# A change to a kernel

A Trainium2 kernel in raw Bass. Each change is traced through the code before it is run; then its result is given, and at the end why.

## The inputs

From the reference program:

~~~python
kernel_name = 'mk_hybrid_d1_jaxref_r8_079c1e'
~~~

The reference program's inputs, by name, type and shape:

~~~text
L0_attn_a_x: float32 [16, 512, 128]
L0_attn_a_norm_w: float32 [128]
L0_attn_a_in_proj_w: float32 [512, 128]
L0_attn_a_conv_w: float32 [256, 4]
L0_attn_a_conv_b: float32 [256]
L0_attn_a_x_proj_w: float32 [40, 256]
L0_attn_a_dt_w: float32 [256, 8]
L0_attn_a_dt_b: float32 [256]
L0_attn_a_A_log: float32 [256, 16]
L0_attn_a_Dp: float32 [256]
L0_attn_a_out_proj_w: float32 [128, 256]
L0_attn_a_ff_w1: float32 [128, 128]
L0_attn_a_ff_b1: float32 [128]
L0_attn_a_ff_w2: float32 [128, 128]
L0_attn_a_ff_b2: float32 [128]
L0_attn_a_ff_ln_w: float32 [128]
L0_attn_a_ff_ln_b: float32 [128]
L0_attn_b_W_in: float32 [128, 128]
L0_attn_b_b_in: float32 [128]
L0_attn_b_B_mat: float32 [128, 16]
L0_attn_b_C_mat: float32 [16, 128]
L0_attn_b_W_B: float32 [128, 128]
L0_attn_b_b_B: float32 [128]
L0_attn_b_W_D: float32 [128, 128]
L0_attn_b_b_D: float32 [128]
L0_attn_b_W_out: float32 [128, 128]
L0_attn_b_b_out: float32 [128]
L0_attn_b_W_ig: float32 [128, 16]
L0_attn_b_b_ig: float32 [16]
L0_attn_b_W_fg: float32 [128, 16]
L0_attn_b_b_fg: float32 [16]
L0_attn_b_gamma: float32 [128]
L0_attn_b_beta: float32 [128]
L0_ffn_w_q: float32 [128, 1024]
L0_ffn_keys: float32 [8, 32, 2, 64]
L0_ffn_w_down: float32 [8192, 128]
L0_ffn_w_up: float32 [8192, 128]
~~~

## The kernel

This version passes the check below. Parts that the changes do not touch are left out, as marked.

~~~python
from contextlib import ExitStack
import concourse.bass as bass
from concourse import mybir
ALU = mybir.AluOpType
ACT = mybir.ActivationFunctionType
F32 = mybir.dt.float32
BF16 = mybir.dt.bfloat16
I32 = mybir.dt.int32
U32 = mybir.dt.uint32
AX_X = mybir.AxisListType.X
P = 128
NB, T = 16, 512
NT = T // P
DI = 256
NH = DI // P
NS = 16
NK = 4
DR = 8
HEADS, KEYS, DK = 8, 32, 64
GR = 2 * HEADS
SIM = GR * KEYS
EPS = 1e-5
EXP_AND_LN = "natural_log_exp_and_others"
GELU_AND_TANH = "gelu_and_others"
SILU = "silu_and_others"
SIGMOID = "sigmoid_and_others"
BC = 2 * NS
PART = (0, 64, 96)
DT0 = 32
IG, FG, BX = 0, 32, 64
NDA = 4
NBC = 3
NP = 4
NCR = 1
BUFFER = [n % NP for n in range(NS)]
HALF = NT // 2
SPREAD = [(0, 0)] + [x for n in range(NS) for x in ((0, n + 1), (1, n)) if x[1] < NS]
LEAD = 3
PRE, CORE, POST = "pre", "core", "post"
OFFSET = {PRE: 1, CORE: 0, POST: -1}
DEPTH = 4
LAST_ITERATION = NB - 1 + DEPTH
LOOP_FROM, LOOP_TO = 5, 15
TURN = 4 * NS
SLOTS = {
    "pe_turn_x": (PRE, (5,)),
    "pe_conv": (PRE, (14, 18, 21, 26)),
    "pe_xproj": (PRE, (32,)),
# ... lines 49 to 128 left out
LAST_SLOTS = {
# ... lines 130 to 188 left out
POOL_STATES = (1, 9, 11)
DVE_STATES = tuple(n for n in range(NS) if n not in POOL_STATES)
def offset(phase, slot):
    return OFFSET[phase] - slot // TURN
def due(stage, i, q, slot):
    phase, slots = SLOTS[stage]
    last = isinstance(i, int) and i >= NB and stage in LAST_SLOTS
    for k, own in enumerate(slots):
        new = LAST_SLOTS[stage][1][k] if last else own
        both = last and i == NB and new // TURN < own // TURN
        for x in (own, new) if both else (new,):
            o = offset(phase, x)
            assert -DEPTH <= o <= OFFSET[phase] and new // TURN <= own // TURN
            if x % TURN == slot and (not isinstance(i, int) or 0 <= i + o < NB):
                yield i + o, (q + o) % 2, k
def at(b, per, k=0):
    return b * per + (k + 1)
def later(b):
    return not (isinstance(b, int) and b == 0)
def second(b):
    return not (isinstance(b, int) and b < 2)
def phases(i):
    return {p for p, o in OFFSET.items() if p != POST and 0 <= i + o < NB}
def run_pipeline(eng, iteration):
    iteration(-1, 1, phases(-1))
    for i in range(LOOP_FROM):
        iteration(i, i % 2, phases(i))
    every = {PRE, CORE}
    with eng.Fori(LOOP_FROM, LOOP_TO - 1, 2) as i:
        iteration(i, LOOP_FROM % 2, every)
        iteration(i + 1, 1 - LOOP_FROM % 2, every)
    for i in range(LOOP_TO, LAST_ITERATION + 1):
        iteration(i, i % 2, phases(i))
def build(nc, A):
    with ExitStack() as ctx:
        def sb(name, shape, dt=F32):
            return ctx.enter_context(nc.sbuf_tensor(name, shape, dt))
        def sem(name):
            return ctx.enter_context(nc.semaphore(name))
        ident = sb("ident", [P, P])
        pick = sb("pick", [P, BC], BF16)
        w_taps = sb("w_taps", [P, NK, DI])
        w_res = sb("w_res", [P, DI])
        w_xproj = sb("w_xproj", [P, NH, P])
        w_dt = sb("w_dt", [P, DI])
        w_out = sb("w_out", [P, NH, P])
        w_ff1 = sb("w_ff1", [P, P])
        w_ff2 = sb("w_ff2", [P, P])
        w_xp = sb("w_xp", [P, P])
        w_gate = sb("w_gate", [P, P])
        w_c = sb("w_c", [P, P])
        w_d = sb("w_d", [P, P])
        w_y = sb("w_y", [P, P])
        w_sim = sb("w_sim", [P, SIM])
# ... lines 243 to 247 left out
        decay = sb("decay", [P, NH, NS])
        norm_w = sb("norm_w", [P, 1])
        conv_b = sb("conv_b", [P, NH])
        dt_b = sb("dt_b", [P, NH])
        d_skip = sb("d_skip", [P, NH])
        b_ff1 = sb("b_ff1", [P, 1])
        b_ff2 = sb("b_ff2", [P, 1])
        b_xp = sb("b_xp", [P, 1])
        b_y = sb("b_y", [P, 1])
        b_xpy = sb("b_xpy", [P, 1])
        b_d = sb("b_d", [P, 1])
        b_gate = sb("b_gate", [P, 1])
        b_wb = sb("b_wb", [P, 1])
        b_bx = sb("b_bx", [P, 1])
        b_mat = sb("b_mat", [P, NS])
        eps = sb("eps", [P, 1])
# ... lines 264 to 267 left out
        xrT = sb("xrT", [P, NK - 1 + T])
        ucs = [sb(f"ucs{q}", [P, 2 * NH, T]) for q in range(2)]
        dbl = sb("dbl", [P, T])
        split = [sb(f"split{q}", [P, T], BF16) for q in range(2)]
# ... lines 272 to 276 left out
        dA = sb("dA", [P, NDA, NH, T])
# ... lines 278 to 289 left out
        xpT, gates = (sb(n, [P, T]) for n in ("xpT", "gates"))
# ... lines 291 to 327 left out
        bcast = [ctx.enter_context(nc.psum_tensor(f"bcast{k}", [P, 1, T], F32)) for k in range(NBC)]
        ysum = ctx.enter_context(nc.psum_tensor("ysum", [P, NH, T], F32))
        bank = [ctx.enter_context(nc.psum_tensor(f"bank{k}", [P, T], F32)) for k in range(3)]
        weights_in = sem("weights_in")
        cleared = sem("cleared")
        made = sem("made")
        folded = sem("folded")
        x_loaded = sem("x_loaded")
# ... lines 336 to 339 left out
        p_scale = sem("p_scale")
# ... lines 341 to 410 left out
        wq_t = tmp1[0:DK, 0:GR * P].rearrange("c (g d) -> c g d", g=GR)
        key_t = tmp2[0:DK, 0:SIM].rearrange("c (g k) -> c g k", g=GR)
        in_t = tmp2[:, 512:1024]
        wb_t = tmp2[:, 1024:1024 + P]
        taps = tmp3[:, 0:NK * DI].rearrange("p (k d) -> p k d", k=NK)
        rank_i = e1.rows[:, 3, 0:2, :].rearrange("p a b -> p (a b)").bitcast(I32)
        def everywhere(row):
            return row.partition_broadcast(P)
        loads = [
            (in_t, A["in_proj_t"]), (wq_t, A["wq_t"]), (key_t, A["key_t"]), (wb_t, A["wb_t"]),
            (taps.rearrange("p k d -> p (k d)"), everywhere(A["taps"])),
            (ln_w[:], everywhere(A["ln_w"])), (ln_b[:], everywhere(A["ln_b"])),
            (gamma[:], everywhere(A["gamma"])), (beta[:], everywhere(A["beta"])),
            (w_out[:], A["out_t"]), (w_ff1[:], A["ff1_t"]),
            (w_ff2[:], A["ff2_t"]), (w_xp[:], A["W_in"]),
            (w_d[:], A["W_D"]),
            (w_y[:], A["W_out"]), (decay[:], A["A_log"]), (norm_w[:], A["norm_w"]),
            (conv_b[:], A["conv_b"]), (dt_b[:], A["dt_b"]), (d_skip[:], A["Dp"]), (b_ff1[:], A["b1"]),
            (b_ff2[:], A["b2"]), (b_xp[:], A["b_in"]), (b_y[:], A["b_out"]), (b_d[:], A["b_D"]),
            (b_wb[:], A["b_B"]), (b_mat[:], A["B_mat"]),
        ]
        padded_loads = [
            (w_xproj[:, :, DT0:DT0 + DR], A["xproj_t"][:, :, 0:DR]), (w_dt[DT0:DT0 + DR, :], A["dt_w_t"]),
            (w_gate[:, IG:IG + NS], A["W_ig"]), (w_gate[:, FG:FG + NS], A["W_fg"]),
            (w_c[IG:IG + NS, :], A["C_mat"]), (b_gate[IG:IG + NS, :], A["b_ig"]),
            (b_gate[FG:FG + NS, :], A["b_fg"]),
        ] + [(w_xproj[:, :, r:r + BC], A["xproj_t"][:, :, DR:DR + BC]) for r in PART]
        LOADS = len(loads) + len(padded_loads)
        with nc.Block() as setup:
            @setup.sync
            def _(sp):
                sp.dma_start(x_in[:], A["x"][0]).then_inc(x_loaded, 16)
                for dst, src in loads[0::2]:
                    sp.dma_start(dst, src).then_inc(weights_in, 16)
                sp.wait_ge(cleared, 1)
                for dst, src in padded_loads[0::2]:
                    sp.dma_start(dst, src).then_inc(weights_in, 16)
            @setup.gpsimd
            def _(pool):
                pool.memset(ident[:], 0.0).then_inc(made, 1)
                pool.wait_ge(made, 1)
                pool.affine_select(out=ident[:], in_=ident[:], compare_op=ALU.not_equal, fill=1.0, base=0,
                                   pattern=[[-1, P]], channel_multiplier=1).then_inc(made, 1)
                pool.iota(rank_i, pattern=[[0, GR], [-1, KEYS]], base=KEYS, channel_multiplier=0).then_inc(made, 1)
            @setup.vector
            def _(dve):
                for tile in (w_xproj, w_dt, w_gate, w_c, b_gate, gates, dA, xrT, split[0], split[1], dbl):
                    nc.vector.memset(tile[:], 0.0)
                nc.vector.memset(eps[:], EPS).then_inc(cleared, 1)
                dve.wait_ge(made, 3)
                nc.vector.tensor_copy(rank_rev[:], rank_i)
                dve.wait_ge(cleared, 1)
                nc.vector.tensor_tensor(pick[:], ident[:, 0:BC], ident[:, PART[1]:PART[1] + BC],
                                        ALU.add).then_inc(cleared, 1)
                dve.wait_ge(cleared, 2)
                nc.vector.tensor_tensor(pick[:], pick[:], ident[:, PART[2]:PART[2] + BC], ALU.add)
                dve.wait_ge(weights_in, 16 * LOADS)
                nc.vector.tensor_scalar(in_t, in_t, norm_w[:, 0:1], None, ALU.mult).then_inc(cleared, 1)
                dve.wait_ge(cleared, 3)
                nc.vector.tensor_copy(w_res[:], in_t[:, DI:2 * DI])
                for k in range(NK):
                    nc.vector.tensor_tensor(w_taps[:, k, :], in_t[:, 0:DI], taps[:, k, :], ALU.mult)
                nc.vector.tensor_tensor(b_xpy[:], b_xp[:], b_y[:], ALU.add)
                dve.wait_ge(folded, 1)
                nc.vector.tensor_copy(w_sim[:], bank[0][:])
                nc.vector.tensor_copy(w_gate[:, BX:BX + NS], bank[1][:, 0:NS])
                nc.vector.tensor_copy(b_bx[0:NS, :], bank[1][0:NS, NS:NS + 1]).then_inc(cleared, 1)
                dve.wait_ge(folded, 2)
                nc.vector.tensor_tensor(b_ff1[:], b_ff1[:], bank[2][:, 0:1], ALU.subtract)
                nc.vector.tensor_tensor(b_d[:], b_d[:], bank[2][:, 1:2], ALU.subtract)
                nc.vector.tensor_tensor(b_gate[0:FG + NS, :], b_gate[0:FG + NS, :], bank[2][0:FG + NS, 2:3], ALU.subtract)
                nc.vector.tensor_tensor(b_bx[0:NS, :], b_bx[0:NS, :], bank[2][BX:BX + NS, 2:3],
                                        ALU.subtract).then_inc(cleared, 1)
            @setup.scalar
            def _(act):
                for dst, src in loads[1::2]:
                    act.dma_start(dst, src).then_inc(weights_in, 16)
                act.wait_ge(cleared, 1)
                for dst, src in padded_loads[1::2]:
                    act.dma_start(dst, src).then_inc(weights_in, 16)
                act.wait_ge(weights_in, 16 * LOADS)
                nc.scalar.activation(decay[:], decay[:], ACT.Exp).then_inc(p_scale, 1)
                act.wait_ge(p_scale, 1)
                nc.scalar.mul(decay[:], decay[:], -1.0).then_inc(p_scale, 1)
            @setup.tensor
            def _(pe):
                pe.wait_ge(weights_in, 16 * LOADS)
                for g in range(GR):
                    nc.tensor.matmul(bank[0][:, g * KEYS:(g + 1) * KEYS], wq_t[:, g, :], key_t[:, g, :],
                                     start=True, stop=True, skip_group_check=True)
                nc.tensor.matmul(bank[1][:, 0:NS], wb_t, b_mat[:], start=True, stop=True, skip_group_check=True)
                nc.tensor.matmul(bank[1][0:NS, NS:NS + 1], b_mat[:], b_wb[:], start=True, stop=True,
                                 skip_group_check=True).then_inc(folded, 1)
                nc.tensor.matmul(bank[2][:, 0:1], w_ff1[:], b_ff2[:], start=True, stop=True, skip_group_check=True)
                nc.tensor.matmul(bank[2][:, 1:2], w_d[:], b_y[:], start=True, stop=True, skip_group_check=True)
                pe.wait_ge(cleared, 4)
                nc.tensor.matmul(bank[2][:, 2:3], w_gate[:], b_y[:], start=True, stop=True,
                                 skip_group_check=True).then_inc(folded, 1)
        P_SCALE0 = 2
        def multiplied(c, n):
            if n in POOL_STATES:
                return pool_read, at(c, len(POOL_STATES), POOL_STATES.index(n))
            return read_out, at(c, len(DVE_STATES), DVE_STATES.index(n))
        def spread_used(c, k):
            w, n = SPREAD[k]
            if w == 0:
                return fed, at(c, NS, n)
            if n in POOL_STATES:
                return c_kept, at(c, len(POOL_STATES), POOL_STATES.index(n))
            return multiplied(c, n)
        block = ctx.enter_context(nc.Block())
        @block.sync
        def _(sp):
            def iteration(i, q, has):
                b = {p: i + o for p, o in OFFSET.items()}
                if PRE in has:
                    n = b[PRE]
                    if later(n):
                        sp.wait_ge(p_normed, at(n - 1, 1))
                        sp.wait_ge(p_kept, at(n - 1, 1))
                    if later(n):
                        sp.dma_start(x_in[:], A["x"][n]).then_inc(x_loaded, 16)
                for slot in range(TURN):
                    for m, r, _ in due("sp_xres", i, q, slot):
                        if later(m):
                            sp.wait_ge(x1_done, at(m - 1, 1))
                        sp.dma_start(x_res[:].rearrange("p (a d) -> p a d", a=NT),
                                     A["x"][m]).then_inc(xres_loaded, 16)
                    for m, r, _ in due("sp_store", i, q, slot):
                        sp.wait_ge(e2.added, at(m, 2, 1))
                        sp.dma_start(A["y"][m], x3[r][:]).then_inc(stored, 16)
            run_pipeline(sp, iteration)
            sp.wait_ge(stored, 16 * NB)
        @block.tensor
        def _(pe):
            busy, half_done = {}, set()
            def claim(k, i):
                assert k not in half_done
                if k in busy:
                    s, per, nth, off = busy[k]
                    pe.wait_ge(s, at(i + off, per, nth))
            def fill(k, i, m, stage, step, s, per, nth=0):
                phase, slots = SLOTS[stage]
                busy[k] = (s, per, nth, m - i if isinstance(i, int) else offset(phase, slots[step]))
            def turn(k, src, s):
                for t in range(NT):
                    mm = nc.tensor.transpose(bank[k][:, t * P:(t + 1) * P], src[:, t, :], ident[:])
                mm.then_inc(s, 1)
            def experts_sim(e, k, i, m, stage, t):
                claim(k, i)
                if t == 0:
                    pe.wait_ge(e.turned_sb, at(m, 1))
                nc.tensor.matmul(bank[k][:], e.xnT[:, t * P:(t + 1) * P], w_sim[:], start=True,
                                 stop=True).then_inc(e.sim, 1)
                fill(k, i, m, stage, t, e.masked, NT, t)
            def experts_sum(e, k, i, m, stage, half, residual):
# ... lines 567 to 571 left out
                else:
                    pe.wait_ge(e.added, at(m, 2, 0))
                nc.tensor.matmul(total, ident[:], residual[:, tiles, :], start=True, stop=False,
                                 skip_group_check=True)
                pe.wait_ge(e.scaled, at(m, NT, (half + 1) * HALF - 1))
                for h in range(HEADS):
                    mm = nc.tensor.matmul(total, ident[:], e.rows[:, tiles, h, P:2 * P], start=False,
                                          stop=(h == HEADS - 1), skip_group_check=True)
                mm.then_inc(e.summed, 1)
                if half == 1:
                    half_done.remove(k)
                    fill(k, i, m, stage, half, e.added, 2, 1)
            def iteration(i, q, has):
                for k in busy:
                    s, per, nth, off = busy[k]
                    busy[k] = (s, per, nth, off - 1)
                b = {p: i + o for p, o in OFFSET.items()}
                def spread(c, part, k):
                    w, n = SPREAD[k]
                    if k == 0:
                        pe.wait_ge(split_done, at(c, 1))
                    if k >= NBC:
                        pe.wait_ge(*spread_used(c, k - NBC))
                    elif later(c):
                        pe.wait_ge(*spread_used(c - 1, max(x for x in range(2 * NS) if x % NBC == k)))
                    r = w * NS + n
                    nc.tensor.matmul(bcast[k % NBC][:, 0, :], pick[:, r:r + 1].to_broadcast([P, P]), part[:],
                                     start=True, stop=True).then_inc((b_spread, c_spread)[w], 1)
                for slot in range(TURN):
                    n, part = divmod(slot, TURN // NS)
# ... lines 602 to 615 left out
                    for m, r, _ in due("pe_skip", i, q, slot):
                        pe.wait_ge(skip_scaled, at(m, 1))
                        for j in range(NH):
                            nc.tensor.matmul(ysum[:, j, :], ident[:], ucs[r][:, j, :], start=False, stop=False)
                    for m, r, k in due("pe_sim_e2", i, q, slot):
                        experts_sim(e2, 0, i, m, "pe_sim_e2", k)
                    for m, r, _ in due("pe_turn_x", i, q, slot):
                        claim(0, i)
                        pe.wait_ge(p_normed, at(m, 1))
                        turn(0, xr, p_turned)
                        fill(0, i, m, "pe_turn_x", 0, p_turned_sb, 1)
                    for m, r, k in due("pe_conv", i, q, slot):
                        claim(0, i)
                        if k == 0:
                            pe.wait_ge(p_turned_sb, at(m, 1))
                        if k < NH:
                            for tap in range(NK):
                                mm = nc.tensor.matmul(bank[0][:], w_taps[:, tap, k * P:(k + 1) * P],
# ... lines 634 to 639 left out
                    for m, r, _ in due("pe_xproj", i, q, slot):
                        claim(0, i)
                        pe.wait_ge(silu_done, at(m, 1))
                        for j in range(NH):
                            mm = nc.tensor.matmul(bank[0][:], w_xproj[:, j, :], ucs[r][:, j, :],
# ... lines 645 to 647 left out
                    for m, r, k in due("pe_dt", i, q, slot):
                        claim(0, i)
                        if k == 0:
                            pe.wait_ge(dbl_sb, at(m, 1))
                        nc.tensor.matmul(bank[0][:], w_dt[:, k * P:(k + 1) * P], dbl[:], start=True,
                                         stop=True).then_inc(dt_mm, 1)
                        fill(0, i, m, "pe_dt", k, dt_sb, NH, k)
                    for m, r, _ in due("pe_turn_e2", i, q, slot):
                        claim(0, i)
                        pe.wait_ge(e2.normed, at(m, 1))
                        turn(0, e2.xn, e2.turned)
                        fill(0, i, m, "pe_turn_e2", 0, e2.turned_sb, 1)
                    if PRE in has and slot == TURN - 1:
                        for k in range(1, NBC):
                            spread(b[PRE], split[1 - q], k)
                    for m, r, _ in due("pe_out", i, q, slot):
                        claim(1, i)
                        pe.wait_ge(y_gated, at(m, 1))
                        pe.wait_ge(p_kept, at(m, 1))
                        for j in range(NH):
                            nc.tensor.matmul(bank[1][:], w_out[:, j, :], ucs[r][:, j, :], start=(j == 0),
# ... lines 669 to 735 left out
        def _(act):
            table = [None]
            def needs(name):
                if table[0] != name:
                    act.preload_act_table_set(name)
                    table[0] = name
            def inverse_root(var, ln, out, logged, ln_at, done):
                nc.scalar.activation(ln[:], var, ACT.Ln, bias=eps[:, 0:1]).then_inc(logged, 1)
                act.wait_ge(logged, ln_at)
                nc.scalar.activation(out[:], ln[:], ACT.Exp, scale=-0.5).then_inc(done, 1)
            def normalise(dst, src, scale, offset, s):
                for t in range(NT):
                    op = nc.scalar.activation(dst[:, t, :], src[:, t, :], ACT.Identity, scale=scale[:, t:t + 1],
                                              bias=offset[:, t:t + 1])
                op.then_inc(s, 1)
            def tokens(k):
                return bank[k][:].rearrange("p (t d) -> p t d", t=NT)
            def experts_rstd(e, m):
                needs(EXP_AND_LN)
                act.wait_ge(e.stats, at(m, 2, 1))
                inverse_root(e.mv[:, :, 1], e.ln, e.rs, e.logged, at(m, 1), e.rstd)
            def experts_turned(e, k, m):
                act.wait_ge(e.turned, at(m, 1))
                nc.scalar.activation(e.xnT[:], bank[k][:], ACT.Copy).then_inc(e.turned_sb, 1)
            def experts_gelu(e, m, half):
                tiles = slice(half * HALF, (half + 1) * HALF)
                needs(GELU_AND_TANH)
                act.wait_ge(e.dotted, at(m, NT, (half + 1) * HALF - 1))
                nc.scalar.activation(e.act[:, tiles, :], e.dot[:, tiles, :], ACT.Gelu).then_inc(e.gelu, 1)
            def experts_out(e, k, dst, m, half):
                tiles = slice(half * HALF, (half + 1) * HALF)
                act.wait_ge(e.summed, at(m, 2, half))
                nc.scalar.activation(dst[:, tiles, :], tokens(k)[:, tiles, :], ACT.Copy).then_inc(e.added, 1)
            def experts_scale(e, m, t):
                if t % HALF == 0:
                    act.wait_ge(e.weighed, at(m, 2, t // HALF))
                for h in range(HEADS):
                    row = e.rows[:, t, h, P:2 * P]
                    op = nc.scalar.activation(row, row, ACT.Copy, scale=e.coef[:, t, h:h + 1])
                op.then_inc(e.scaled, 1)
            def iteration(i, q, has):
                b = {p: i + o for p, o in OFFSET.items()}
                def decays_of(n):
                    c = b[CORE]
                    needs(EXP_AND_LN)
                    if n == 0:
                        act.wait_ge(delta_done, at(c, 1))
                    if n >= NDA:
                        act.wait_ge(scanned, at(c, NS, n - NDA))
                    elif later(c):
                        act.wait_ge(scanned, at(c - 1, NS, NS + n - NDA))
                    for j in range(NH):
                        op = nc.scalar.activation(dA[:, n % NDA, j, 1:T], delta[q][:, j, 1:T], ACT.Exp,
                                                  scale=decay[:, j, n:n + 1])
                    op.then_inc(decays, 1)
                for slot in range(TURN):
                    n, part = divmod(slot, TURN // NS)
                    if CORE in has and part == 0:
                        for k in range(LEAD + 1) if n == 0 else [n + LEAD] if n + LEAD < NS else []:
                            decays_of(k)
                        if n in POOL_STATES:
# ... lines 797 to 800 left out
                            elif later(c):
                                act.wait_ge(pool_read, at(c - 1, len(POOL_STATES), len(POOL_STATES) + k - NCR))
                            nc.scalar.activation(c_row[:, k % NCR, :], bcast[SPREAD.index((1, n)) % NBC][:, 0, :],
                                                 ACT.Copy).then_inc(c_kept, 1)
# ... lines 805 to 809 left out
                        needs(EXP_AND_LN)
                        act.wait_ge(p_square, at(m, 2, 1))
                        inverse_root(m20[:], ln0, rr0, p_logged, at(m, 2, 1), p_rstd)
                    for m, r, _ in due("act_out", i, q, slot):
                        act.wait_ge(a_out, at(m, 1))
                        if later(m):
                            act.wait_ge(x1_done, at(m - 1, 1))
                        nc.scalar.activation(outT[:], bank[1][:], ACT.Identity,
                                             bias=b_ff2[:, 0:1]).then_inc(a_out_sb, 1)
                    for m, r, _ in due("act_tanh", i, q, slot):
                        needs(GELU_AND_TANH)
                        act.wait_ge(b_y_mm, at(m, 1))
                        nc.scalar.activation(xnbT[:], bank[2][:], ACT.Tanh, bias=b_d[:, 0:1]).then_inc(b_y_sb, 1)
                    for m, r, k in due("act_gelu_e1", i, q, slot):
                        experts_gelu(e1, m, k)
# ... lines 825 to 934 left out
        def _(dve):
            def statistics(src, st, mv, s, base):
                for t in range(NT):
                    op = nc.vector.bn_stats(st[:, t, :], src[:, t, :])
                op.then_inc(s, 1)
                dve.wait_ge(s, base)
                nc.vector.memset(idle_dve[:], 0.0)
                for t in range(NT):
                    op = nc.vector.bn_aggr(mv[:, t, :], st[:, t, :])
                op.then_inc(s, 1)
            def tokens(k):
                return bank[k][:].rearrange("p (t d) -> p t d", t=NT)
            def negative_mean(out, mv, scale, s):
                nc.vector.scalar_tensor_tensor(out=out[:], in0=mv[:, :, 0], scalar=-1.0, in1=scale[:],
                                               op0=ALU.mult, op1=ALU.mult).then_inc(s, 1)
            def normalise(dst, src, mv, scale, s):
                for t in range(NT):
                    op = nc.vector.tensor_scalar(dst[:, t, :], src[:, t, :], mv[:, t, 0:1], scale[:, t:t + 1],
                                                 ALU.subtract, ALU.mult)
                op.then_inc(s, 1)
# ... lines 955 to 988 left out
            def experts_dot(e, n, t):
                dve.wait_ge(e.fetched[t], (n + 1) * (16 * HEADS))
                for h in range(HEADS):
                    row = e.rows[:, t, h, 0:P]
                    op = nc.vector.tensor_tensor_reduce(row, row, e.xn[:, t, :], 1.0, 0.0, ALU.mult, ALU.add,
                                                        e.dot[:, t, h:h + 1])
                op.then_inc(e.dotted, 1)
            def experts_weigh(e, n, half):
                tiles = slice(half * HALF, (half + 1) * HALF)
                dve.wait_ge(e.gelu, at(n, 2, half))
                nc.vector.scalar_tensor_tensor(out=e.coef[:, tiles, :], in0=e.score[:, tiles, :], scalar=0.0,
                                               in1=e.act[:, tiles, :], op0=ALU.max,
                                               op1=ALU.mult).then_inc(e.weighed, 1)
            def iteration(i, q, has):
                b = {p: i + o for p, o in OFFSET.items()}
                def spread_tile(w, n):
                    return bcast[SPREAD.index((w, n)) % NBC][:].to_broadcast([P, NH, T])
                def feed(c, src, n):
                    if n == 0:
                        dve.wait_ge(du_done, at(c, 1))
                    dve.wait_ge(b_spread, at(c, NS, n))
                    before = [k for k in range(n) if BUFFER[k] == BUFFER[n]]
                    if before:
                        dve.wait_ge(y_sum, at(c, NS, before[-1]))
                    elif later(c):
                        dve.wait_ge(y_sum, at(c - 1, NS, max(k for k in range(NS) if BUFFER[k] == BUFFER[n])))
                    nc.vector.tensor_tensor(hp[:, BUFFER[n], :, :], src[:], spread_tile(0, n),
                                            ALU.mult).then_inc(fed, 1)
                for slot in range(TURN):
                    n, part = divmod(slot, TURN // NS)
                    if CORE in has and part == 0:
# ... lines 1020 to 1023 left out
                        nc.vector.tensor_tensor_scan(flat, dA[:, n % NDA, :, :].rearrange("p a b -> p (a b)"), flat,
                                                     0.0, ALU.mult, ALU.add).then_inc(scanned, 1)
                    if CORE in has and part == 1 and n + 1 < NS:
                        feed(b[CORE], du[q], n + 1)
                    if CORE in has and part == 2 and n in DVE_STATES:
# ... lines 1029 to 1031 left out
                        dve.wait_ge(scanned, at(c, NS, n))
                        nc.vector.tensor_tensor(state, state, spread_tile(1, n), ALU.mult).then_inc(read_out, 1)
                    for m, r, _ in due("dve_norm_x", i, q, slot):
                        dve.wait_ge(p_rstd, at(m, 2, 1))
                        nc.vector.tensor_tensor(s20[:], rs0[:], rr0[:], ALU.mult).then_inc(p_scale, 1)
                        dve.wait_ge(p_scale, P_SCALE0 + at(m, 1))
                        if later(m):
                            dve.wait_ge(p_turned, at(m - 1, 1))
                        normalise(xr, x_in, mv0, s20, p_normed)
                    for m, r, t in due("dve_dot_e1", i, q, slot):
                        experts_dot(e1, m, t)
                    for m, r, t in due("dve_dot_e2", i, q, slot):
                        experts_dot(e2, m, t)
# ... lines 1045 to 1097 left out
                    for m, r, _ in due("dve_scan_b", i, q, slot):
                        dve.wait_ge(b_gate_sb, at(m, 1))
                        nc.vector.scalar_tensor_tensor(out=gates[IG:IG + NS, :], in0=bank[2][BX:BX + NS, :],
                                                       scalar=b_bx[0:NS, 0:1], in1=gates[IG:IG + NS, :],
                                                       op0=ALU.add, op1=ALU.mult).then_inc(b_fed, 1)
                        dve.wait_ge(b_fed, at(m, 1))
                        nc.vector.tensor_tensor_scan(gates[IG:IG + NS, :], gates[FG:FG + NS, :], gates[IG:IG + NS, :],
                                                     0.0, ALU.mult, ALU.add).then_inc(b_scanned, 1)
                    for m, r, k in due("dve_weigh_e2", i, q, slot):
                        experts_weigh(e2, m, k)
                if PRE in has:
                    feed(b[PRE], du[1 - q], 0)
                if CORE in has:
                    c = b[CORE]
                    dve.wait_ge(y_sum, at(c, NS, NS - 1))
                    nc.vector.tensor_tensor(ucs[q][:, 0:NH, :], ysum[:], ucs[q][:, NH:2 * NH, :],
                                            ALU.mult).then_inc(y_gated, 1)
            run_pipeline(dve, iteration)
        @block.gpsimd
        def _(pool):
            def fetch(e, n, t):
                if t % HALF == 0:
                    pool.wait_ge(e.indexed, at(n, 2, t // HALF))
                    if later(n):
                        pool.wait_ge(e.summed, at(n - 1, 2, t // HALF))
                    pool.sem_inc(e.opened, 1)
                for h in range(HEADS):
                    pool.indirect_dma_start(
                        e.rows[:, t, h, :], None, A["experts"],
                        bass.IndirectOffsetOnAxis(ap=e.index[:, t, h:h + 1], axis=0)).then_inc(e.fetched[t], 16)
            def affine(rows, scale, shift, s, n):
                pool.tensor_tensor(rows, rows, scale[:].unsqueeze(1).to_broadcast([P, NT, P]),
                                   ALU.mult).then_inc(s, 1)
                pool.wait_ge(s, at(n, 2, 0))
                pool.tensor_tensor(rows, rows, shift[:].unsqueeze(1).to_broadcast([P, NT, P]),
                                   ALU.add).then_inc(s, 1)
                pool.wait_ge(s, at(n, 2, 1))
            def iteration(i, q, has):
                b = {p: i + o for p, o in OFFSET.items()}
                for slot in range(TURN):
                    n, part = divmod(slot, TURN // NS)
                    if CORE in has and part == 0 and n in POOL_STATES:
                        c, k = b[CORE], POOL_STATES.index(n)
                        pool.wait_ge(scanned, at(c, NS, n))
                        pool.wait_ge(c_kept, at(c, len(POOL_STATES), k))
                        state = hp[:, BUFFER[n], :, :]
                        pool.tensor_tensor(state, state,
                                           c_row[:, k % NCR, :].unsqueeze(1).to_broadcast([P, NH, T]),
                                           ALU.mult).then_inc(pool_read, 1)
                    for m, r, _ in due("pool_x1", i, q, slot):
                        z = outT[:].rearrange("p (t d) -> p t d", t=NT)
                        pool.wait_ge(xres_loaded, (m + 1) * 16)
                        pool.wait_ge(a_normed, at(m, 1))
                        affine(z, ln_w, ln_b, a_affine, m)
                        if second(m):
                            pool.wait_ge(e1.added, at(m - 2, 2, 1))
                        pool.tensor_tensor(x1[r][:], z, x_res[:].rearrange("p (t d) -> p t d", t=NT),
                                           ALU.add).then_inc(x1_done, 1)
                    for m, r, _ in due("pool_x3", i, q, slot):
                        pool.wait_ge(c_normed, at(m, 1))
                        affine(xnb[:], gamma, beta, b_affine, m)
                        if second(m):
                            pool.wait_ge(stored, (m - 1) * 16)
                        pool.tensor_tensor(x3[r][:], xnb[:], x2[:], ALU.add).then_inc(x3_done, 1)
                    for m, r, _ in due("pool_rest", i, q, slot):
                        if later(m):
                            pool.wait_ge(delta_done, at(m - 1, 1))
                        pool.wait_ge(dbl_sb, at(m, 1))
                        pool.tensor_tensor(rest, dbl[:], split[r][:], ALU.subtract).then_inc(rest1, 1)
                        pool.wait_ge(part2, at(m, 1))
                        pool.tensor_tensor(rest, rest, split[r][:], ALU.subtract).then_inc(rest2, 1)
                    for m, r, _ in due("pool_delta", i, q, slot):
                        pool.wait_ge(dt_log, at(m, 1))
                        pool.tensor_tensor(delta[r][:], delta[r][:], soft[:], ALU.add).then_inc(delta_done, 1)
                        pool.wait_ge(delta_done, at(m, 1))
                        if second(m):
                            pool.wait_ge(fed, at(m - 2, NS, NS - 1))
                        pool.tensor_tensor(du[r][:], delta[r][:], ucs[r][:, 0:NH, :], ALU.mult).then_inc(du_done, 1)
                    for m, r, t in due("pool_fetch_e2", i, q, slot):
                        fetch(e2, m, t)
                    for m, r, t in due("pool_fetch_e1", i, q, slot):
                        fetch(e1, m, t)
            run_pipeline(pool, iteration)
def kernel(**inputs):
# ... lines 1182 to 1184 left out
    def a(name):
        return np.asarray(inputs["L0_attn_a_" + name])
    def b(name):
        return np.asarray(inputs["L0_attn_b_" + name])
    def f(name):
        return np.asarray(inputs["L0_ffn_" + name])
    def halves(v):
        return v.reshape(NH, P, -1).transpose(1, 0, 2)
# ... lines 1193 to 1218 left out
    tensors = {k: nc.dram_tensor("in_" + k, v.shape, mybir.dt.from_np(v.dtype), kind="ExternalInput").ap()
               for k, v in data.items()}
    tensors["x"] = tensors["x"].rearrange("b (t p) d -> b p t d", p=P)
    y = nc.dram_tensor("y", (NB, T, P), F32, kind="ExternalOutput").ap()
# ... lines 1223 to 1226 left out
~~~

## The check

Each version is built for the chip and then run in the instruction-level simulator with its race detector on. The run must end, and the outputs must be finite and agree with the reference within bounds. A version can fail by a data race, a semaphore race, a deadlock, NaN or inf, wrong values, a read of memory that it has not written, or a refusal by the build. The simulator fills memory that was never written with NaN and refuses most reads of bytes that still belong to an earlier tile.

## Change 1, to the kernel above

~~~diff
--- before.py
+++ after.py
@@ -42,6 +42,7 @@
 LAST_ITERATION = NB - 1 + DEPTH
 LOOP_FROM, LOOP_TO = 5, 15
 TURN = 4 * NS
+TAPS_SLOT = 7
 SLOTS = {
     "pe_turn_x": (PRE, (5,)),
     "pe_conv": (PRE, (14, 18, 21, 26)),
@@ -328,7 +329,10 @@
         bcast = [ctx.enter_context(nc.psum_tensor(f"bcast{k}", [P, 1, T], F32)) for k in range(NBC)]
         ysum = ctx.enter_context(nc.psum_tensor("ysum", [P, NH, T], F32))
         bank = [ctx.enter_context(nc.psum_tensor(f"bank{k}", [P, T], F32)) for k in range(3)]
+        first_in = sem("first_in")
         weights_in = sem("weights_in")
+        tapped = sem("tapped")
+        decay_made = sem("decay_made")
         cleared = sem("cleared")
         made = sem("made")
         folded = sem("folded")
@@ -416,34 +420,38 @@
         rank_i = e1.rows[:, 3, 0:2, :].rearrange("p a b -> p (a b)").bitcast(I32)
         def everywhere(row):
             return row.partition_broadcast(P)
+        first_loads = [
+            (in_t, A["in_proj_t"]), (taps.rearrange("p k d -> p (k d)"), everywhere(A["taps"])),
+            (norm_w[:], A["norm_w"]), (conv_b[:], A["conv_b"]), (dt_b[:], A["dt_b"]), (decay[:], A["A_log"]),
+        ]
+        first_padded = [
+            (w_xproj[:, :, DT0:DT0 + DR], A["xproj_t"][:, :, 0:DR]), (w_dt[DT0:DT0 + DR, :], A["dt_w_t"]),
+        ] + [(w_xproj[:, :, r:r + BC], A["xproj_t"][:, :, DR:DR + BC]) for r in PART]
         loads = [
-            (in_t, A["in_proj_t"]), (wq_t, A["wq_t"]), (key_t, A["key_t"]), (wb_t, A["wb_t"]),
-            (taps.rearrange("p k d -> p (k d)"), everywhere(A["taps"])),
+            (wq_t, A["wq_t"]), (key_t, A["key_t"]), (wb_t, A["wb_t"]), (d_skip[:], A["Dp"]),
             (ln_w[:], everywhere(A["ln_w"])), (ln_b[:], everywhere(A["ln_b"])),
             (gamma[:], everywhere(A["gamma"])), (beta[:], everywhere(A["beta"])),
             (w_out[:], A["out_t"]), (w_ff1[:], A["ff1_t"]),
             (w_ff2[:], A["ff2_t"]), (w_xp[:], A["W_in"]),
-            (w_d[:], A["W_D"]),
-            (w_y[:], A["W_out"]), (decay[:], A["A_log"]), (norm_w[:], A["norm_w"]),
-            (conv_b[:], A["conv_b"]), (dt_b[:], A["dt_b"]), (d_skip[:], A["Dp"]), (b_ff1[:], A["b1"]),
+            (w_d[:], A["W_D"]), (w_y[:], A["W_out"]), (b_ff1[:], A["b1"]),
             (b_ff2[:], A["b2"]), (b_xp[:], A["b_in"]), (b_y[:], A["b_out"]), (b_d[:], A["b_D"]),
             (b_wb[:], A["b_B"]), (b_mat[:], A["B_mat"]),
-        ]
-        padded_loads = [
-            (w_xproj[:, :, DT0:DT0 + DR], A["xproj_t"][:, :, 0:DR]), (w_dt[DT0:DT0 + DR, :], A["dt_w_t"]),
             (w_gate[:, IG:IG + NS], A["W_ig"]), (w_gate[:, FG:FG + NS], A["W_fg"]),
             (w_c[IG:IG + NS, :], A["C_mat"]), (b_gate[IG:IG + NS, :], A["b_ig"]),
             (b_gate[FG:FG + NS, :], A["b_fg"]),
-        ] + [(w_xproj[:, :, r:r + BC], A["xproj_t"][:, :, DR:DR + BC]) for r in PART]
-        LOADS = len(loads) + len(padded_loads)
+        ]
+        FIRST = len(first_loads) + len(first_padded)
+        LOADS = len(loads)
         with nc.Block() as setup:
             @setup.sync
             def _(sp):
                 sp.dma_start(x_in[:], A["x"][0]).then_inc(x_loaded, 16)
-                for dst, src in loads[0::2]:
-                    sp.dma_start(dst, src).then_inc(weights_in, 16)
+                for dst, src in first_loads[1::2]:
+                    sp.dma_start(dst, src).then_inc(first_in, 16)
                 sp.wait_ge(cleared, 1)
-                for dst, src in padded_loads[0::2]:
+                for dst, src in first_padded[1::2]:
+                    sp.dma_start(dst, src).then_inc(first_in, 16)
+                for dst, src in loads[1::2]:
                     sp.dma_start(dst, src).then_inc(weights_in, 16)
             @setup.gpsimd
             def _(pool):
@@ -454,9 +462,13 @@
                 pool.iota(rank_i, pattern=[[0, GR], [-1, KEYS]], base=KEYS, channel_multiplier=0).then_inc(made, 1)
             @setup.vector
             def _(dve):
-                for tile in (w_xproj, w_dt, w_gate, w_c, b_gate, gates, dA, xrT, split[0], split[1], dbl):
+                for tile in (w_xproj, w_dt, w_gate, w_c):
                     nc.vector.memset(tile[:], 0.0)
-                nc.vector.memset(eps[:], EPS).then_inc(cleared, 1)
+                nc.vector.memset(b_gate[:], 0.0).then_inc(cleared, 1)
+                for tile in (xrT, split[0], split[1], dbl, gates):
+                    nc.vector.memset(tile[:], 0.0)
+                nc.vector.memset(dA[:, :, :, 0:1], 0.0)
+                nc.vector.memset(eps[:], EPS)
                 dve.wait_ge(made, 3)
                 nc.vector.tensor_copy(rank_rev[:], rank_i)
                 dve.wait_ge(cleared, 1)
@@ -464,49 +476,15 @@
                                         ALU.add).then_inc(cleared, 1)
                 dve.wait_ge(cleared, 2)
                 nc.vector.tensor_tensor(pick[:], pick[:], ident[:, PART[2]:PART[2] + BC], ALU.add)
-                dve.wait_ge(weights_in, 16 * LOADS)
-                nc.vector.tensor_scalar(in_t, in_t, norm_w[:, 0:1], None, ALU.mult).then_inc(cleared, 1)
-                dve.wait_ge(cleared, 3)
-                nc.vector.tensor_copy(w_res[:], in_t[:, DI:2 * DI])
-                for k in range(NK):
-                    nc.vector.tensor_tensor(w_taps[:, k, :], in_t[:, 0:DI], taps[:, k, :], ALU.mult)
-                nc.vector.tensor_tensor(b_xpy[:], b_xp[:], b_y[:], ALU.add)
-                dve.wait_ge(folded, 1)
-                nc.vector.tensor_copy(w_sim[:], bank[0][:])
-                nc.vector.tensor_copy(w_gate[:, BX:BX + NS], bank[1][:, 0:NS])
-                nc.vector.tensor_copy(b_bx[0:NS, :], bank[1][0:NS, NS:NS + 1]).then_inc(cleared, 1)
-                dve.wait_ge(folded, 2)
-                nc.vector.tensor_tensor(b_ff1[:], b_ff1[:], bank[2][:, 0:1], ALU.subtract)
-                nc.vector.tensor_tensor(b_d[:], b_d[:], bank[2][:, 1:2], ALU.subtract)
-                nc.vector.tensor_tensor(b_gate[0:FG + NS, :], b_gate[0:FG + NS, :], bank[2][0:FG + NS, 2:3], ALU.subtract)
-                nc.vector.tensor_tensor(b_bx[0:NS, :], b_bx[0:NS, :], bank[2][BX:BX + NS, 2:3],
-                                        ALU.subtract).then_inc(cleared, 1)
             @setup.scalar
             def _(act):
-                for dst, src in loads[1::2]:
+                for dst, src in first_loads[0::2]:
+                    act.dma_start(dst, src).then_inc(first_in, 16)
+                act.wait_ge(cleared, 1)
+                for dst, src in first_padded[0::2]:
+                    act.dma_start(dst, src).then_inc(first_in, 16)
+                for dst, src in loads[0::2]:
                     act.dma_start(dst, src).then_inc(weights_in, 16)
-                act.wait_ge(cleared, 1)
-                for dst, src in padded_loads[1::2]:
-                    act.dma_start(dst, src).then_inc(weights_in, 16)
-                act.wait_ge(weights_in, 16 * LOADS)
-                nc.scalar.activation(decay[:], decay[:], ACT.Exp).then_inc(p_scale, 1)
-                act.wait_ge(p_scale, 1)
-                nc.scalar.mul(decay[:], decay[:], -1.0).then_inc(p_scale, 1)
-            @setup.tensor
-            def _(pe):
-                pe.wait_ge(weights_in, 16 * LOADS)
-                for g in range(GR):
-                    nc.tensor.matmul(bank[0][:, g * KEYS:(g + 1) * KEYS], wq_t[:, g, :], key_t[:, g, :],
-                                     start=True, stop=True, skip_group_check=True)
-                nc.tensor.matmul(bank[1][:, 0:NS], wb_t, b_mat[:], start=True, stop=True, skip_group_check=True)
-                nc.tensor.matmul(bank[1][0:NS, NS:NS + 1], b_mat[:], b_wb[:], start=True, stop=True,
-                                 skip_group_check=True).then_inc(folded, 1)
-                nc.tensor.matmul(bank[2][:, 0:1], w_ff1[:], b_ff2[:], start=True, stop=True, skip_group_check=True)
-                nc.tensor.matmul(bank[2][:, 1:2], w_d[:], b_y[:], start=True, stop=True, skip_group_check=True)
-                pe.wait_ge(cleared, 4)
-                nc.tensor.matmul(bank[2][:, 2:3], w_gate[:], b_y[:], start=True, stop=True,
-                                 skip_group_check=True).then_inc(folded, 1)
-        P_SCALE0 = 2
         def multiplied(c, n):
             if n in POOL_STATES:
                 return pool_read, at(c, len(POOL_STATES), POOL_STATES.index(n))
@@ -518,6 +496,7 @@
             if n in POOL_STATES:
                 return c_kept, at(c, len(POOL_STATES), POOL_STATES.index(n))
             return multiplied(c, n)
+        small = bank[2]
         block = ctx.enter_context(nc.Block())
         @block.sync
         def _(sp):
@@ -581,10 +560,25 @@
                 if half == 1:
                     half_done.remove(k)
                     fill(k, i, m, stage, half, e.added, 2, 1)
+            def fold_weights():
+                pe.wait_ge(weights_in, 16 * LOADS)
+                for g in range(GR):
+                    nc.tensor.matmul(bank[1][:, g * KEYS:(g + 1) * KEYS], wq_t[:, g, :], key_t[:, g, :],
+                                     start=True, stop=True, skip_group_check=True)
+                nc.tensor.matmul(small[:, 8:8 + NS], wb_t, b_mat[:], start=True, stop=True, skip_group_check=True)
+                nc.tensor.matmul(small[0:NS, 8 + NS:9 + NS], b_mat[:], b_wb[:], start=True, stop=True,
+                                 skip_group_check=True).then_inc(folded, 1)
+                nc.tensor.matmul(small[:, 0:1], w_ff1[:], b_ff2[:], start=True, stop=True, skip_group_check=True)
+                nc.tensor.matmul(small[:, 1:2], w_d[:], b_y[:], start=True, stop=True, skip_group_check=True)
+                pe.wait_ge(cleared, 3)
+                nc.tensor.matmul(small[:, 2:3], w_gate[:], b_y[:], start=True, stop=True,
+                                 skip_group_check=True).then_inc(folded, 1)
             def iteration(i, q, has):
                 for k in busy:
                     s, per, nth, off = busy[k]
                     busy[k] = (s, per, nth, off - 1)
+                if isinstance(i, int) and i == 0:
+                    pe.wait_ge(cleared, 4)
                 b = {p: i + o for p, o in OFFSET.items()}
                 def spread(c, part, k):
                     w, n = SPREAD[k]
@@ -627,6 +621,7 @@
                     for m, r, k in due("pe_conv", i, q, slot):
                         claim(0, i)
                         if k == 0:
+                            pe.wait_ge(tapped, 2)
                             pe.wait_ge(p_turned_sb, at(m, 1))
                         if k < NH:
                             for tap in range(NK):
@@ -660,6 +655,8 @@
                     if PRE in has and slot == TURN - 1:
                         for k in range(1, NBC):
                             spread(b[PRE], split[1 - q], k)
+                    if isinstance(i, int) and i == -1 and slot == TURN - 1:
+                        fold_weights()
                     for m, r, _ in due("pe_out", i, q, slot):
                         claim(1, i)
                         pe.wait_ge(y_gated, at(m, 1))
@@ -779,6 +776,7 @@
                     c = b[CORE]
                     needs(EXP_AND_LN)
                     if n == 0:
+                        act.wait_ge(decay_made, 2)
                         act.wait_ge(delta_done, at(c, 1))
                     if n >= NDA:
                         act.wait_ge(scanned, at(c, NS, n - NDA))
@@ -810,6 +808,12 @@
                         needs(EXP_AND_LN)
                         act.wait_ge(p_square, at(m, 2, 1))
                         inverse_root(m20[:], ln0, rr0, p_logged, at(m, 2, 1), p_rstd)
+                    if isinstance(i, int) and i == -1 and slot == TURN - 1:
+                        needs(EXP_AND_LN)
+                        act.wait_ge(first_in, 16 * FIRST)
+                        nc.scalar.activation(decay[:], decay[:], ACT.Exp).then_inc(decay_made, 1)
+                        act.wait_ge(decay_made, 1)
+                        nc.scalar.mul(decay[:], decay[:], -1.0).then_inc(decay_made, 1)
                     for m, r, _ in due("act_out", i, q, slot):
                         act.wait_ge(a_out, at(m, 1))
                         if later(m):
@@ -999,6 +1003,27 @@
                 nc.vector.scalar_tensor_tensor(out=e.coef[:, tiles, :], in0=e.score[:, tiles, :], scalar=0.0,
                                                in1=e.act[:, tiles, :], op0=ALU.max,
                                                op1=ALU.mult).then_inc(e.weighed, 1)
+            def scale_taps():
+                dve.wait_ge(first_in, 16 * FIRST)
+                nc.vector.tensor_scalar(in_t, in_t, norm_w[:, 0:1], None, ALU.mult).then_inc(tapped, 1)
+                dve.wait_ge(tapped, 1)
+                nc.vector.tensor_copy(w_res[:], in_t[:, DI:2 * DI])
+                for k in range(NK):
+                    op = nc.vector.tensor_tensor(w_taps[:, k, :], in_t[:, 0:DI], taps[:, k, :], ALU.mult)
+                op.then_inc(tapped, 1)
+            def fold_biases():
+                dve.wait_ge(weights_in, 16 * LOADS)
+                nc.vector.tensor_tensor(b_xpy[:], b_xp[:], b_y[:], ALU.add)
+                dve.wait_ge(folded, 1)
+                nc.vector.tensor_copy(w_sim[:], bank[1][:])
+                nc.vector.tensor_copy(w_gate[:, BX:BX + NS], small[:, 8:8 + NS])
+                nc.vector.tensor_copy(b_bx[0:NS, :], small[0:NS, 8 + NS:9 + NS]).then_inc(cleared, 1)
+                dve.wait_ge(folded, 2)
+                nc.vector.tensor_tensor(b_ff1[:], b_ff1[:], small[:, 0:1], ALU.subtract)
+                nc.vector.tensor_tensor(b_d[:], b_d[:], small[:, 1:2], ALU.subtract)
+                nc.vector.tensor_tensor(b_gate[0:FG + NS, :], b_gate[0:FG + NS, :], small[0:FG + NS, 2:3], ALU.subtract)
+                nc.vector.tensor_tensor(b_bx[0:NS, :], b_bx[0:NS, :], small[BX:BX + NS, 2:3],
+                                        ALU.subtract).then_inc(cleared, 1)
             def iteration(i, q, has):
                 b = {p: i + o for p, o in OFFSET.items()}
                 def spread_tile(w, n):
@@ -1034,10 +1059,12 @@
                     for m, r, _ in due("dve_norm_x", i, q, slot):
                         dve.wait_ge(p_rstd, at(m, 2, 1))
                         nc.vector.tensor_tensor(s20[:], rs0[:], rr0[:], ALU.mult).then_inc(p_scale, 1)
-                        dve.wait_ge(p_scale, P_SCALE0 + at(m, 1))
+                        dve.wait_ge(p_scale, at(m, 1))
                         if later(m):
                             dve.wait_ge(p_turned, at(m - 1, 1))
                         normalise(xr, x_in, mv0, s20, p_normed)
+                    if isinstance(i, int) and i == -1 and slot == TAPS_SLOT:
+                        scale_taps()
                     for m, r, t in due("dve_dot_e1", i, q, slot):
                         experts_dot(e1, m, t)
                     for m, r, t in due("dve_dot_e2", i, q, slot):
@@ -1105,6 +1132,8 @@
                                                      0.0, ALU.mult, ALU.add).then_inc(b_scanned, 1)
                     for m, r, k in due("dve_weigh_e2", i, q, slot):
                         experts_weigh(e2, m, k)
+                if isinstance(i, int) and i == -1:
+                    fold_biases()
                 if PRE in has:
                     feed(b[PRE], du[1 - q], 0)
                 if CORE in has:
~~~

### Trace

1. Hunks in order.
- Constant `TAPS_SLOT = 7`.
- New semaphores `first_in`, `tapped`, `decay_made`.
- Load lists split into `first_loads`/`first_padded` (on `first_in`) and `loads` (on `weights_in`); issue order on sync and scalar changed.
- Setup memsets: `cleared` now rises at `b_gate`; `dA` cleared only at `[:, :, :, 0:1]`.
- Setup loses the in_proj scaling, tap products, folding, `decay` activation and `P_SCALE0`.
- `small = bank[2]`; the tensor engine gains `fold_weights` (banks 1 and 2), a wait `cleared >= 4` at i == 0, and `tapped >= 2` before the convolution.
- Scalar: `decay` made at slot 63 of iteration -1; `decays_of(0)` waits `decay_made >= 2`.
- Vector: `scale_taps` at slot 7, `fold_biases` at the end of iteration -1, and the `p_scale` wait without its base of 2.

2. Load counts. `first_loads` has 6 entries and `first_padded` 2 + 3 = 5, so FIRST = 11 and the wait is 176. Sync issues 3 + 2, scalar 3 + 3: 11. `loads` has 21 plain and 5 padded entries, 26, so the wait is 416; even and odd halves are both issued. The old lists had 27 + 10 = 37 = 11 + 26. No tensor is lost. The full totals are awaited, which meets the Trainium skill's DMA rule that only the full count shows all data landed.

3. Do padded loads race with the memsets? `w_xproj, w_dt, w_gate, w_c` are cleared first, then `b_gate` increments `cleared` to 1. Both DMA queues wait `cleared >= 1` before any padded destination. The memsets after it (`xrT`, `split`, `dbl`, `gates`, `dA`, `eps`) touch no DMA destination of the printed lists. Closed.

4. `cleared` values: 1 at `b_gate`, 2 at the first `pick` add, 3 after the `b_bx` copy, 4 after the last subtraction. All increments are on the vector queue. The tensor engine waits for 3 in `fold_weights` and 4 at i == 0. These match.

5. `dA` columns 1 to 511 are no longer cleared. `decays_of` writes `dA[:, n % NDA, j, 1:T]` for both j, and the scan reads columns 0 to 511 of slot n % 4. Column 0 is the memset, the rest the activation. For n = 0 to 3 the scalar engine fills four distinct slots at slot 0; for n = 4 it waits `scanned` of n = 0. The vector wait on `decays` lies in lines 1020 to 1023, left out and unchanged.

6. First-load readers. `scale_taps` waits 176, scales `in_t`, raises `tapped` to 1, waits for it, writes `w_res` and four `w_taps`, then raises it to 2. The convolution at slot 14 waits `tapped >= 2`, so `w_taps`, `w_res`, and through the vector wait `w_xproj` and `w_dt`, are landed for the tensor engine. `conv_b` and `dt_b` serve results of later matmuls; their consumers are left out. The waits on sources cannot block, since every DMA was issued in setup.

7. `decay`. At i == -1, slot 63, scalar waits 176, takes Exp (1), waits, multiplies by -1 (2). CORE first appears at i = 0, so `decays_of(0)` comes later on the same queue and waits for 2. `p_scale` now starts at 0, and `at(m, 1)` = m + 1 gives 1, 2, ..., 16 for blocks 0 to 15, one increment each. Consistent.

8. Is there a deadlock in the fold? Tensor: `weights_in` 416, bank 1 and part of bank 2, `folded` 1, two more matmuls, wait `cleared >= 3`, `folded` 2. Vector: all slots of i = -1, wait `folded >= 1`, copies, `cleared` 3, wait `folded >= 2`, subtractions, `cleared` 4. Tensor then enters i = 0. The chain is linear. The `feed` for block 0 comes after `cleared` 4, so it cannot withhold it. No cycle.

9. Are banks 1 and 2 free at i = -1? Only PRE stages with slots under 64 give m = 0; CORE stages give m = -1. The printed PRE tensor stages claim bank 0. Bank 1 is next claimed after the `cleared >= 4` wait at i = 0, which follows the vector reads. Entry and exit of the fold are guarded.

10. Inside the fold, which engine holds bank 2 when? Tensor issues `matmul(small[:, 8:8 + NS], ...)`, then `matmul(small[0:NS, 8 + NS:9 + NS], ...).then_inc(folded, 1)`. With no wait it goes on to `matmul(small[:, 0:1], w_ff1[:], b_ff2[:], ...)` and `matmul(small[:, 1:2], w_d[:], b_y[:], ...)`. Only after these stands `pe.wait_ge(cleared, 3)`.
Vector, after `folded >= 1`, runs `tensor_copy(w_sim[:], bank[1][:])`, then `tensor_copy(w_gate[:, BX:BX + NS], small[:, 8:8 + NS])` and the `b_bx` copy from `small[0:NS, 24:25]`.

11. Could the bytes be disjoint and so harmless? Writes take columns 0 and 1 (bytes 0 to 7), reads columns 8 to 24 (bytes 32 to 99), all within one 2 KiB bank and on shared partitions 0 to 127. The Trainium skill's PSUM page says that a TensorE write and a VectorE read on one bank and quadrant at once raise a collision even at disjoint columns, and asks for a guard by bank and quadrant. Bytes do not settle it; an ordering is required.

12. Does any line order them? `folded` 1 is attached to the matmul before the two writes. `folded` 2 is waited for only after the copies. `cleared` 3 is raised after the copies but waited for only after both writes. Neither direction exists. The old setup differed: the copies after `folded` 1 read `bank[0]` and `bank[1]` while the writes went to `bank[2]`. Merging both groups into `small` removed that separation.

13. Does the timing save it? The 512-column copy of bank 1 comes first on vector, and the two matmuls are one column wide, so the writes may well finish before `small` is read. That is a matter of duration, not of a semaphore. The printed `experts_sum` waits `e.added` of half 0 before writing other columns of its bank, the kind of guard missing here.

14. Data values: start=True clears written bits but keeps data, per the PSUM page, and nothing accumulates in `small`. The later subtraction reads follow `folded` 2. Values would be right if the accesses did not meet.

15. Remaining places. `tmp1`, `tmp2`, `tmp3` now stay live into iteration -1; their owners are in left-out lines. `d_skip` stays on `weights_in`, and its consumer is left out. Neither is counted. Operands are otherwise legal: vector reads one PSUM input at most, and matmul outputs stay within a bank.

16. Forecast: counts, `cleared`, `tapped`, `decay_made` and progress all hold. The one fault on printed lines is the unordered pair on `bank[2]`, tensor writes to columns 0 and 1 against vector reads from column 8 on, present on every schedule as a missing order. A PSUM bank conflict is the expected report. A pass remains possible if the check flags only accesses overlapping in time or bytes.

Verdict before the run: it fails with a data race (chance of passing: 27 in 100).

### Result

The version failed with a data race.

~~~text
PsumBankConflict: PSUM bank conflict (core 0): DVE READ(bank2) and the earlier PE WRITE(bank2) both use PSUM bank 7, partitions 0-31, and nothing orders them: the earlier instruction is PE instruction #41 and engine DVE is only synchronized with PE instructions through #39.
Prior Instruction I-298 :  PE Matmult out=[dt.float32@bank2_set+1:[[512, 128], [1, 1]]] in=[dt.float32@b_y_set:[[1, 128], [1, 1]], dt.float32@w_d_set:[[128, 128], [1, 128]]] start_tensor_calc=True stop_tensor_calc=True tile_size=(128, 128) tile_position=(0, 0) 
Current Instruction I-4935 : DVE TensorCopy out=[dt.float32@w_gate_set+64:[[128, 128], [1, 16]]] in=[dt.float32@bank2_set+8:[[512, 128], [1, 16]]] 
~~~

## Trying a fix

Steps 10 to 12 found this fault: the message's PE #41 writes column 1 of `bank2` from `w_d`, and I-4935 reads from column 8 into `w_gate`. The wait `cleared >= 3` must precede both column writes, #41 and the `w_ff1` one.

~~~diff
--- before.py
+++ after.py
@@ -569,7 +569,7 @@
                 nc.tensor.matmul(small[0:NS, 8 + NS:9 + NS], b_mat[:], b_wb[:], start=True, stop=True,
                                  skip_group_check=True).then_inc(folded, 1)
+                pe.wait_ge(cleared, 3)
                 nc.tensor.matmul(small[:, 0:1], w_ff1[:], b_ff2[:], start=True, stop=True, skip_group_check=True)
                 nc.tensor.matmul(small[:, 1:2], w_d[:], b_y[:], start=True, stop=True, skip_group_check=True)
-                pe.wait_ge(cleared, 3)
                 nc.tensor.matmul(small[:, 2:3], w_gate[:], b_y[:], start=True, stop=True,
                                  skip_group_check=True).then_inc(folded, 1)
~~~

`cleared` reaches 3 on the `b_bx` copy, after both copies out of `small`, so every later write to bank 2 follows those reads. Vector needs only `folded >= 1` to get there, so no cycle arises and no count changes. The subtractions still follow `folded >= 2`. The remaining risk is a hidden clash over `tmp1`, `tmp2` or `tmp3`, whose definitions are in left-out lines. Chance of passing: 80 in 100.

The patched version passed the check.

The run confirms that `cleared >= 3` ahead of both column writes orders them after the copies from `small`; it was not run on a chip. The patch cures the fault and gives up those two matmuls' overlap with the copies. "Must precede" is too strong: issuing both before the matmul that raises `folded` would also order them. "Needs only `folded >= 1`" leaves out vector's waits in iteration -1 and `dve.wait_ge(weights_in, 16 * LOADS)`; the tensor engine passes that same `weights_in` count before it raises `folded`, so that wait closes no cycle. The risk over `tmp1` to `tmp3` was a guess at left-out lines.

## Why change 1 failed

The rule that decides the case, from the Trainium skill's PSUM page, is to guard by bank and quadrant, so disjoint columns are no protection. Before the change the copies after `folded >= 1` read `bank[0]` and `bank[1]` while the unwaited writes went to `bank[2]`.

A chip is exposed too: the page measured errors and wrong reads when such accesses overlap, disjoint columns included. Whether these short ones overlap is not run.

The trace in hindsight. The forecast was right. Steps 10 to 12 decided it: they name the reading copy, the `w_d` matmul and both missing directions, and they hold. Recounted: FIRST 11 and wait 176, LOADS 26 and wait 416, old total 37, reads in bytes 32 to 99; all stand. Step 13's "the writes may well finish before" is a guess about timing, and its reading of `experts_sum` leans on partly left-out lines; steps 5 and 9 lean on left-out code too, the latter for the unprinted stage slots. The failing run settles the doubt in step 16: the check flags a missing order even on disjoint bytes. The patched version's pass agrees with step 8: the fold still ends with the wait placed earlier.

To carry over. When results that sat in separate PSUM banks are merged into one, check by bank and quadrant, not by column, that every write issued after the producer's semaphore increment is ordered with the other engine's reads.
